# Raw Bass kernel for a full DLRM forward pass: searchsorted offsets, staircase embedding pooling, bottom MLP, pairwise interaction and top MLP on five engine streams

A Trainium2 kernel in raw Bass, reviewed for correctness before it was run.

## The reference

~~~python
import numpy as np
import jax
import jax.numpy as jnp
def _softmax(x, axis=-1):
    return jax.nn.softmax(x, axis=axis)
def _gelu(x):
    return jax.nn.gelu(x, approximate=True)
def _silu(x):
    return jax.nn.silu(x)
def _sigmoid(x):
    return jax.nn.sigmoid(x)
def _layernorm(x, axis=-1, eps=1e-05):
    m = jnp.mean(x, axis=axis, keepdims=True)
    v = jnp.var(x, axis=axis, keepdims=True)
    return (x - m) / jnp.sqrt(v + eps)
def _scatter_add(tgt, idx, src, axis=0):
    return tgt.at[idx].add(src)
def _segment_sum(src, seg, n):
    return jax.ops.segment_sum(src, seg, n)
kernel_name = 'mk_rec_standalone_d1_rec_r8_165e10'
def setup_inputs(seed: int=0):
    np.random.seed(seed)
    _w = jnp.asarray
    def _rec_inputs():
        import jax
        import jax.numpy as jnp
        _rk = jax.random.key(seed)
        r_dense_x = -0.00338568 + 1.0005 * jax.random.normal(jax.random.fold_in(_rk, 1), (2048, 13), jnp.float32)
        r_sparse_off = jax.random.randint(jax.random.fold_in(_rk, 2), (26, 2048), 0, 2048, jnp.int32)
        return (r_dense_x, r_sparse_off)
    r_dense_x, r_sparse_off = _rec_inputs()
    def _L0_rec_setup():
        import jax, jax.numpy as jnp
        import numpy as np
        NUM_SPARSE = 26
        EMB_ROWS = 12500
        D = 64
        B = 2048
        NUM_DENSE = 13
        NUM_FEA = NUM_SPARSE + 1
        def _emb_bag_sum(table, idx, off):
            seg = jnp.searchsorted(off, jnp.arange(idx.shape[0]), side='right') - 1
            return jax.ops.segment_sum(table[idx], seg, num_segments=off.shape[0])
        def _forward(dense_x, sparse_off, sparse_idx, emb_tables, W_bot0, b_bot0, W_bot1, b_bot1, W_bot2, b_bot2, W_top0, b_top0, W_top1, b_top1, W_top2, b_top2):
            x = jax.nn.relu(dense_x @ W_bot0 + b_bot0)
            x = jax.nn.relu(x @ W_bot1 + b_bot1)
            x = jax.nn.relu(x @ W_bot2 + b_bot2)
            pooled = jax.vmap(_emb_bag_sum)(emb_tables, sparse_idx, sparse_off)
            T = jnp.concatenate([x[:, None, :], jnp.transpose(pooled, (1, 0, 2))], axis=1)
            Z = jnp.einsum('bik,bjk->bij', T, T)
            li, lj = np.triu_indices(NUM_FEA, k=1)
            z = jnp.concatenate([x, Z[:, li, lj]], axis=1)
            y = jax.nn.relu(z @ W_top0 + b_top0)
            y = jax.nn.relu(y @ W_top1 + b_top1)
            y = y @ W_top2 + b_top2
            return jax.nn.sigmoid(y[:, 0])
        key = jax.random.key(seed)
        ks = jax.random.split(key, 12)
        inp = {}
        inp['dense_x'] = jax.random.normal(ks[0], (B, NUM_DENSE), dtype=jnp.float32)
        inp['sparse_off'] = jnp.tile(jnp.arange(B, dtype=jnp.int64)[None, :], (NUM_SPARSE, 1))
        inp['sparse_idx'] = jax.random.randint(ks[1], (NUM_SPARSE, B), 0, EMB_ROWS, dtype=jnp.int64)
        inp['emb_tables'] = jax.random.uniform(ks[2], (NUM_SPARSE, EMB_ROWS, D), dtype=jnp.float32, minval=-0.01, maxval=0.01)
        def lin(k, fan_in, fan_out):
            lim = (6.0 / (fan_in + fan_out)) ** 0.5
            return jax.random.uniform(k, (fan_in, fan_out), dtype=jnp.float32, minval=-lim, maxval=lim)
        inp['W_bot0'] = lin(ks[3], NUM_DENSE, 512)
        inp['b_bot0'] = jnp.zeros((512,), jnp.float32)
        inp['W_bot1'] = lin(ks[4], 512, 256)
        inp['b_bot1'] = jnp.zeros((256,), jnp.float32)
        inp['W_bot2'] = lin(ks[5], 256, D)
        inp['b_bot2'] = jnp.zeros((D,), jnp.float32)
        inter = NUM_FEA * (NUM_FEA - 1) // 2 + D
        inp['W_top0'] = lin(ks[6], inter, 512)
        inp['b_top0'] = jnp.zeros((512,), jnp.float32)
        inp['W_top1'] = lin(ks[7], 512, 256)
        inp['b_top1'] = jnp.zeros((256,), jnp.float32)
        inp['W_top2'] = lin(ks[8], 256, 1)
        inp['b_top2'] = jnp.zeros((1,), jnp.float32)
        return inp
    _L0_rec_all = _L0_rec_setup()
    _L0_rec_in = {k: v for k, v in _L0_rec_all.items() if k in ('sparse_idx', 'emb_tables', 'W_bot0', 'b_bot0', 'W_bot1', 'b_bot1', 'W_bot2', 'b_bot2', 'W_top0', 'b_top0', 'W_top1', 'b_top1', 'W_top2', 'b_top2')}
    del _L0_rec_all
    return {'r_dense_x': r_dense_x, 'r_sparse_off': r_sparse_off, 'L0_rec_sparse_idx': _L0_rec_in['sparse_idx'], 'L0_rec_emb_tables': _L0_rec_in['emb_tables'], 'L0_rec_W_bot0': _L0_rec_in['W_bot0'], 'L0_rec_b_bot0': _L0_rec_in['b_bot0'], 'L0_rec_W_bot1': _L0_rec_in['W_bot1'], 'L0_rec_b_bot1': _L0_rec_in['b_bot1'], 'L0_rec_W_bot2': _L0_rec_in['W_bot2'], 'L0_rec_b_bot2': _L0_rec_in['b_bot2'], 'L0_rec_W_top0': _L0_rec_in['W_top0'], 'L0_rec_b_top0': _L0_rec_in['b_top0'], 'L0_rec_W_top1': _L0_rec_in['W_top1'], 'L0_rec_b_top1': _L0_rec_in['b_top1'], 'L0_rec_W_top2': _L0_rec_in['W_top2'], 'L0_rec_b_top2': _L0_rec_in['b_top2']}
def reference(r_dense_x, r_sparse_off, L0_rec_sparse_idx, L0_rec_emb_tables, L0_rec_W_bot0, L0_rec_b_bot0, L0_rec_W_bot1, L0_rec_b_bot1, L0_rec_W_bot2, L0_rec_b_bot2, L0_rec_W_top0, L0_rec_b_top0, L0_rec_W_top1, L0_rec_b_top1, L0_rec_W_top2, L0_rec_b_top2):
    import jax
    import jax.numpy as jnp
    def _L0_rec_ref(dense_x, sparse_off, sparse_idx, emb_tables, W_bot0, b_bot0, W_bot1, b_bot1, W_bot2, b_bot2, W_top0, b_top0, W_top1, b_top1, W_top2, b_top2):
        import jax, jax.numpy as jnp
        import numpy as np
        NUM_SPARSE = 26
        EMB_ROWS = 12500
        D = 64
        B = 2048
        NUM_DENSE = 13
        NUM_FEA = NUM_SPARSE + 1
        def _emb_bag_sum(table, idx, off):
            seg = jnp.searchsorted(off, jnp.arange(idx.shape[0]), side='right') - 1
            return jax.ops.segment_sum(table[idx], seg, num_segments=off.shape[0])
        def _forward(dense_x, sparse_off, sparse_idx, emb_tables, W_bot0, b_bot0, W_bot1, b_bot1, W_bot2, b_bot2, W_top0, b_top0, W_top1, b_top1, W_top2, b_top2):
            x = jax.nn.relu(dense_x @ W_bot0 + b_bot0)
            x = jax.nn.relu(x @ W_bot1 + b_bot1)
            x = jax.nn.relu(x @ W_bot2 + b_bot2)
            pooled = jax.vmap(_emb_bag_sum)(emb_tables, sparse_idx, sparse_off)
            T = jnp.concatenate([x[:, None, :], jnp.transpose(pooled, (1, 0, 2))], axis=1)
            Z = jnp.einsum('bik,bjk->bij', T, T)
            li, lj = np.triu_indices(NUM_FEA, k=1)
            z = jnp.concatenate([x, Z[:, li, lj]], axis=1)
            y = jax.nn.relu(z @ W_top0 + b_top0)
            y = jax.nn.relu(y @ W_top1 + b_top1)
            y = y @ W_top2 + b_top2
            return jax.nn.sigmoid(y[:, 0])
        return _forward(dense_x, sparse_off, sparse_idx, emb_tables, W_bot0, b_bot0, W_bot1, b_bot1, W_bot2, b_bot2, W_top0, b_top0, W_top1, b_top1, W_top2, b_top2)
    y = _L0_rec_ref(r_dense_x, r_sparse_off, L0_rec_sparse_idx, L0_rec_emb_tables, L0_rec_W_bot0, L0_rec_b_bot0, L0_rec_W_bot1, L0_rec_b_bot1, L0_rec_W_bot2, L0_rec_b_bot2, L0_rec_W_top0, L0_rec_b_top0, L0_rec_W_top1, L0_rec_b_top1, L0_rec_W_top2, L0_rec_b_top2)
    return y
_drawn_inputs = setup_inputs
def setup_inputs(seed=0):
    import zlib
    import numpy as np
    out = dict(_drawn_inputs(seed))
    spreads = {'L0_rec_b_bot0': (0.0, 0.8),
     'L0_rec_b_bot1': (0.0, 0.8),
     'L0_rec_b_bot2': (0.0, 2.0),
     'L0_rec_b_top0': (0.0, 0.467),
     'L0_rec_b_top1': (0.0, 0.8)}
    factors = {'r_dense_x': 6.814,
     'L0_rec_emb_tables': 8.0,
     'L0_rec_W_bot0': 6.688,
     'L0_rec_W_bot1': 5.025,
     'L0_rec_W_bot2': 5.611,
     'L0_rec_W_top2': 3.123}
    for name, (base, spread) in spreads.items():
        noise = np.random.default_rng([zlib.crc32(name.encode()), seed]).standard_normal(out[name].shape)
        drawn = base * np.exp(spread * noise) if base else spread * noise
        out[name] = jnp.asarray(drawn.astype(out[name].dtype))
    for name, factor in factors.items():
        out[name] = (out[name] * factor).astype(out[name].dtype)
    return out
~~~

## The kernel

A first version; none has passed the check yet.

The kernel runs the whole recommendation forward pass in one launch with hand-placed semaphores. It turns the unsorted offsets into monotone thresholds equivalent to the binary search, and counts them with one-hot matmuls to get each position's bag. It then pools each table along a 31-step staircase of position blocks against bag blocks. Gathers, one-hot masks, pooling matmuls, transposes and the bottom MLP overlap across engines. Grams of four bags per matmul then feed the top MLP, with SBUF and PSUM regions reused from phase to phase.

~~~python
from contextlib import ExitStack
import concourse.bass as bass
from concourse import mybir
F32 = mybir.dt.float32
BF16 = mybir.dt.bfloat16
F16 = mybir.dt.float16
I32 = mybir.dt.int32
ALU = mybir.AluOpType
ACT = mybir.ActivationFunctionType
AX = mybir.AxisListType
P = 128
T = 26
FEA = T + 1
ROWS = 12500
D = 64
B = 2048
NB = B // P
HALF = B // 2
STEPS = 2 * NB - 1
DENSE, H0, H1 = 13, 512, 256
Y0, Y1 = 512, 256
CH = 512
NCH = B // CH
QUAD = 4
NJ = (T + QUAD - 1) // QUAD
FPAD = 32
GB = 64
NG = GB // QUAD
BANK = 512
def build(nc, off, idx, tables, xT, Wb0, bb0, Wb1, bb1, Wb2, bb2, Wt0, bt0, Wt1, bt1, Wt2, bt2, out):
    with ExitStack() as ctx:
        def sb(name, shape, dt=F32):
            return ctx.enter_context(nc.sbuf_tensor(name, shape, dt))
        def sem(name):
            return ctx.enter_context(nc.semaphore(name))
        featT = sb("featT", [P, FEA * HALF])
        zs = sb("zs", [P, NJ * B])
        wt0 = sb("wt0", [P, NJ, Y0])
        N0, N1, N2 = H0, H0 // P * H1, H1 // P * D
        HID0, HID1 = H0 // P * CH, H1 // P * CH
        work = sb("work", [P, N0 + N1 + N2 + HID0 + HID1])
        idx_all = sb("idx_all", [P, (T + 2) * NB], I32)
        idx_slot = sb("idx_slot", [P, 2, NB], I32)
        seg = sb("seg", [P, T * NB])
        iota_bag = sb("iota_bag", [P, B], F16)
        ident = sb("ident", [P, P])
        zeros = sb("zeros", [P, BANK], BF16)
        bias = sb("bias", [P, 16])
        cb0, cb1, cb2, ct0, ct1, ct2 = 0, 4, 6, 7, 11, 13
        staged = work[:, 0:2 * GB * FPAD].rearrange("p (a b f) -> p a b f", a=2, b=GB)
        wb0 = work[0:DENSE, 0:N0]
        wb1 = work[:, N0:N0 + N1].rearrange("p (k n) -> p k n", n=H1)
        wb2 = work[:, N0 + N1:N0 + N1 + N2].rearrange("p (k n) -> p k n", n=D)
        hid0 = work[:, N0 + N1 + N2:N0 + N1 + N2 + HID0].rearrange("p (m c) -> p m c", c=CH)
        hid1 = work[:, N0 + N1 + N2 + HID0:].rearrange("p (m c) -> p m c", c=CH)
        y_out = featT[0:1, 0:B]
        wt1 = featT[:, B:B + Y0 // P * Y1].rearrange("p (k n) -> p k n", n=Y1)
        wt2 = featT[:, 2 * B:2 * B + Y1 // P]
        top0 = featT[:, 3 * B:3 * B + Y0 // P * CH].rearrange("p (m c) -> p m c", c=CH)
        top1 = featT[:, 4 * B:4 * B + Y1 // P * CH].rearrange("p (m c) -> p m c", c=CH)
        TN = T * NB
        lt_hi = work[:, 0:TN * NB // 2].bitcast(BF16).rearrange("p (c t h) -> p c t h", c=NB, t=T)
        small = wt0[:, :, :].rearrange("p n y -> p (n y)")
        thr_i = small[:, 0:TN].bitcast(I32)
        lo_i = small[:, TN:2 * TN].bitcast(I32)
        hi_i = small[:, 2 * TN:3 * TN].bitcast(I32)
        lo_f = small[:, 3 * TN:4 * TN]
        hi_f = small[:, 4 * TN:5 * TN]
        idx_raw = small[:, 5 * TN:6 * TN].bitcast(I32)
        idx_base = small[:, 6 * TN:7 * TN].bitcast(I32)
        tiny = small[:, 7 * TN:8 * TN]
        iota_h = tiny[:, 0:16]
        iota_l = tiny[:, 16:80].bitcast(BF16)
        ones = tiny[:, 80:144].bitcast(BF16)
        pick_last = tiny[:, 144:144 + STEPS]
        iota_s = tiny[:, 176:177]
        iota_k = tiny[0:STEPS, 180:196]
        k_of_step = tiny[0:STEPS, 200:200 + T]
        k_int = tiny[0:T, 228:260].bitcast(I32)
        end_i = thr_i[0:STEPS, :]
        end_b = lo_i[0:STEPS, :]
        end_f = hi_f[0:STEPS, :]
        end_m = lo_f[0:STEPS, :]
        passed = small[0:STEPS, 5 * TN:6 * TN]
        at = [0]
        def part(n):
            at[0] += n
            return zs[:, at[0] - n:at[0]]
        rows = part(2 * NB * D).rearrange("p (a r) -> p a r", a=2)
        x_sb = part(B)[0:DENSE, :]
        member = part(STEPS * P).rearrange("p (s b) -> p s b", b=P)
        pooled = part(2 * NB * D).rearrange("p (a r) -> p a r", a=2)
        thr = part(B + 1)[0:T, :]
        k_row = thr[0:1, 0:T * 32].bitcast(I32)
        eq_hi = zs[:, 2 * NB * D + B:2 * NB * D + B + TN * NB // 2].bitcast(BF16)
        eq_hi = eq_hi.rearrange("p (c t h) -> p c t h", c=NB, t=T)
        thr_raw = zs[0:T, (NJ - 1) * B:NJ * B].bitcast(I32)
        off0 = sb("off0", [T, 1])
        ge_flat = featT[:, HALF:FEA * HALF].bitcast(BF16)
        ge_lo = ge_flat.rearrange("p (t c l) -> p t c l", t=T, c=NB)
        ps = ctx.enter_context(nc.psum_tensor("ps", [P, 8 * BANK], F32))
        def bank(n, k=1):
            return ps[:, n * BANK:(n + k) * BANK]
        off_in, idx_in, w_in, x_in = sem("off_in"), sem("idx_in"), sem("w_in"), sem("x_in")
        top_in = sem("top_in")
        consts_ready = sem("consts_ready")
        pool_step = sem("pool_step")
        dve_step = sem("dve_step")
        idx_ready = sem("idx_ready")
        thr_ready = sem("thr_ready")
        thr_turned = sem("thr_turned")
        hot_ready = sem("hot_ready")
        counts_ready = sem("counts_ready")
        seg_ready = sem("seg_ready")
        ends_ready = sem("ends_ready")
        ksteps_ready = sem("ksteps_ready")
        ksteps_turned = sem("ksteps_turned")
        kint_ready = sem("kint_ready")
        krow_in = sem("krow_in")
        slot_ready = sem("slot_ready")
        rows_in = [sem("rows_in_a"), sem("rows_in_b")]
        member_ready = sem("member_ready")
        member_used = sem("member_used")
        acc_read = sem("acc_read")
        turned = sem("turned")
        turned_read = sem("turned_read")
        mlp_made = sem("mlp_made")
        mlp_read = sem("mlp_read")
        pads_ready = sem("pads_ready")
        staged_ready = sem("staged_ready")
        gram_made = sem("gram_made")
        gram_act = sem("gram_act")
        gram_dve = sem("gram_dve")
        top_made = sem("top_made")
        top_read = sem("top_read")
        out_done = sem("out_done")
        pool_held, dve_held, pe_held = sem("pool_held"), sem("dve_held"), sem("pe_held")
        block = ctx.enter_context(nc.Block())
        def stair_registers(engine_type, t):
            _, ks = nc.values_load_multi_w_load_instructions(
                k_row[0:1, bass.ds(t * 32, STEPS)], engines=(engine_type,), min_val=0, max_val=NB - 1,
                skip_runtime_bounds_check_because="k is a count of at most 15 blocks")
            return [nc.s_assert_within(k, max(0, s - NB + 1), min(NB - 1, s), skip_runtime_bounds_check_because="the staircase stays within the blocks")
                    for s, k in enumerate(ks)]
        def gram_share(eng, copy, cs, done):
            with eng.Fori(0, HALF // GB) as mb:
                for half in range(2):
                    eng.wait_ge(gram_made, 2 * mb + half + 5)
                    prod = bank(4 * half, 4).rearrange("p (g j) -> p g j", g=NG)
                    for c in cs:
                        for m in range(QUAD):
                            n = NJ if 1 + m + QUAD * (NJ - 1) < FEA else NJ - 1
                            src = prod[32 * c:32 * c + 32, :, c * FEA + 1 + m:c * FEA + 2 + m + QUAD * (n - 1):QUAD]
                            z = zs[32 * m:32 * m + 32, :].rearrange("p (n b) -> p n b", n=NJ)
                            z = z[:, 0:n, bass.ds(half * HALF + c + mb * GB, NG, QUAD)]
                            last = copy(z.rearrange("p n g -> p g n"), src)
                    last.then_inc(done, 1)
        @block.sync
        def _(sp):
            sp.dma_start(idx_raw, idx).then_inc(idx_in, 16)
            sp.dma_start(thr_raw, off).then_inc(off_in, 16)
            sp.dma_start(x_sb[:, :], xT).then_inc(x_in, 16)
            for col, vec, n, w in ((cb0, bb0, H0, P), (cb1, bb1, H1, P), (cb2, bb2, D, D),
                                   (ct0, bt0, Y0, P), (ct1, bt1, Y1, P), (ct2, bt2, 1, 1)):
                sp.dma_start(bias[0:w, col:col + n // w], vec).then_inc(w_in, 16)
            sp.wait_ge(counts_ready, 1)
            sp.dma_start(wb0, Wb0).then_inc(x_in, 16)
            sp.dma_start(wb1, Wb1.rearrange("(k p) n -> p k n", p=P)).then_inc(x_in, 16)
            sp.dma_start(wb2, Wb2.rearrange("(k p) n -> p k n", p=P)).then_inc(x_in, 16)
            sp.wait_ge(kint_ready, 1)
            sp.dma_start(k_row[0:1, :].rearrange("a (t s) -> a t s", t=T), k_int).then_inc(krow_in, 16)
            sp.wait_ge(krow_in, 16)
            sp.dma_start(wt0[:, :, :], Wt0).then_inc(top_in, 16)
            sp.wait_ge(staged_ready, HALF // GB)
            sp.dma_start(wt1, Wt1.rearrange("(k p) n -> p k n", p=P)).then_inc(top_in, 16)
            sp.dma_start(wt2, Wt2).then_inc(top_in, 16)
            sp.wait_ge(top_read, NCH * 7)
            sp.dma_start(out, y_out[0:1, :]).then_inc(out_done, 16)
            sp.wait_ge(out_done, 16)
        W_IN = 6 * 16
        @block.gpsimd
        def _(pool):
            g = nc.gpsimd
            g.iota(idx_base, [[ROWS, T], [0, NB]], base=0, channel_multiplier=0).then_inc(consts_ready, 1)
            g.memset(ident[:, :], 0.0).then_inc(pool_step, 1)
            g.memset(pick_last, 0.0).then_inc(pool_step, 1)
            pool.wait_ge(pool_step, 2)
            g.affine_select(out=ident[:, :], in_=ident[:, :], compare_op=ALU.not_equal, fill=1.0, base=0,
                            pattern=[[-1, P]], channel_multiplier=1).then_inc(consts_ready, 1)
            g.affine_select(out=pick_last, in_=pick_last, compare_op=ALU.not_equal, fill=1.0, base=-(P - 1),
                            pattern=[[0, STEPS]], channel_multiplier=1).then_inc(consts_ready, 1)
            g.iota(iota_l, [[1, P]], base=0, channel_multiplier=0,
                   allow_small_or_imprecise_dtypes=True).then_inc(consts_ready, 1)
            g.iota(iota_h, [[1, NB]], base=0, channel_multiplier=0,
                   allow_small_or_imprecise_dtypes=True).then_inc(consts_ready, 1)
            g.iota(iota_bag[:, :], [[1, B]], base=0, channel_multiplier=0,
                   allow_small_or_imprecise_dtypes=True).then_inc(consts_ready, 1)
            g.iota(iota_s, [[0, 1]], base=0, channel_multiplier=1,
                   allow_small_or_imprecise_dtypes=True).then_inc(consts_ready, 1)
            g.iota(iota_k, [[1, NB]], base=0, channel_multiplier=0,
                   allow_small_or_imprecise_dtypes=True).then_inc(consts_ready, 1)
            g.memset(ones, 1.0).then_inc(consts_ready, 1)
            g.memset(zeros[:, :], 0.0).then_inc(consts_ready, 1)
            table_rows = tables.rearrange("t r d -> (t r) d")
            with pool.Fori(0, T // 2) as it:
                for par in range(2):
                    pool.wait_ge(slot_ready, 2 * it + par + 1)
                    pool.sem_inc(pool_held, 1)
                    for k in range(NB):
                        g.indirect_dma_start(
                            rows[:, par, k * D:(k + 1) * D], None, table_rows,
                            bass.IndirectOffsetOnAxis(ap=idx_slot[:, par, k:k + 1], axis=0),
                        ).then_inc(rows_in[par], 16)
            pool.wait_ge(pads_ready, 1)
            pool.wait_ge(turned_read, T + 1)
            by_bag = featT[:, :].rearrange("p (f b) -> p f b", f=FEA)
            with pool.Fori(0, HALF // GB // 2) as mb2:
                for slot in range(2):
                    pool.wait_ge(gram_made, 4 * mb2 + 2 * slot + 2)
                    g.tensor_copy(staged[:, slot, :, 0:FEA],
                                  by_bag[:, :, bass.ds(mb2 * (2 * GB) + slot * GB, GB)].rearrange("p f b -> p b f"),
                                  ).then_inc(staged_ready, 1)
        CONSTS = 10
        @block.vector
        def _(dve):
            v = nc.vector
            chain = [0]
            def link(ins):
                chain[0] += 1
                ins.then_inc(dve_step, 1)
                dve.wait_ge(dve_step, chain[0])
            dve.wait_ge(idx_in, 16)
            dve.wait_ge(consts_ready, 1)
            v.memset(idx_all[:, T * NB:], 0)
            v.tensor_tensor(idx_all[:, 0:T * NB], idx_raw, idx_base, ALU.add).then_inc(idx_ready, 1)
            dve.wait_ge(off_in, 16)
            v.memset(thr[:, 0:1], 0.0)
            v.memset(thr[:, B:B + 1], float(B))
            v.tensor_copy(off0[:, :], thr_raw[:, 0:1])
            link(v.tensor_copy(thr[:, 1:B], thr_raw[:, 1:B]))
            s = B // 2
            while s:
                n = B // (2 * s)
                mid = thr[:, s:s + (n - 1) * 2 * s + 1:2 * s]
                left = thr[:, 0:(n - 1) * 2 * s + 1:2 * s]
                right = thr[:, 2 * s:2 * s + (n - 1) * 2 * s + 1:2 * s]
                link(v.tensor_tensor(mid, mid, left, ALU.max))
                link(v.tensor_tensor(mid, mid, right, ALU.min))
                s //= 2
            link(v.tensor_scalar(off0[:, :], off0[:, :], 0.0, None, ALU.max))
            v.tensor_tensor(thr[:, 0:1], off0[:, :], thr[:, 1:2], ALU.min).then_inc(thr_ready, 1)
            dve.wait_ge(consts_ready, CONSTS)
            dve.wait_ge(thr_turned, 1)
            link(v.tensor_copy(thr_i, bank(0)[:, 0:T * NB]))
            link(v.tensor_scalar(lo_i, thr_i, P - 1, None, ALU.bitwise_and))
            link(v.tensor_scalar(hi_i, thr_i, 7, None, ALU.arith_shift_right))
            link(v.tensor_copy(lo_f, lo_i))
            link(v.tensor_copy(hi_f, hi_i))
            hi_b = hi_f.rearrange("p (c t h) -> p c t h", c=NB, h=1).broadcast_to([P, NB, T, NB])
            io_b = iota_h.rearrange("p (a b h) -> p a b h", a=1, b=1).broadcast_to([P, NB, T, NB])
            v.tensor_tensor(eq_hi, hi_b, io_b, ALU.is_equal)
            v.tensor_tensor(lt_hi, hi_b, io_b, ALU.is_lt)
            with dve.Fori(0, T) as t:
                for c in range(NB):
                    last = v.tensor_scalar(
                        ge_flat[:, bass.ds(t * (NB * P) + c * P, P)],
                        iota_l, lo_f[:, bass.ds(t + c * T, 1)], None, ALU.is_ge)
                last.then_inc(hot_ready, 1)
            dve.wait_ge(counts_ready, 1)
            v.tensor_scalar(seg[:, :], bank(1)[:, 0:T * NB], -1.0, None, ALU.add).then_inc(seg_ready, 1)
            dve.wait_ge(ends_ready, 1)
            link(v.tensor_scalar(end_i, bank(2)[0:STEPS, 0:T * NB], 0.0, None, ALU.max))
            link(v.tensor_scalar(end_b, end_i, 7, None, ALU.arith_shift_right))
            link(v.tensor_copy(end_f, end_b))
            link(v.tensor_tensor(end_m.rearrange("p (t k) -> p t k", t=T),
                                 end_f.rearrange("p (t k) -> p t k", t=T),
                                 iota_k.rearrange("p (t k) -> p t k", t=1).broadcast_to([STEPS, T, NB]), ALU.add))
            link(v.tensor_scalar(passed, end_m, iota_s[0:STEPS, :], None, ALU.is_lt))
            v.tensor_reduce(k_of_step, passed.rearrange("p (t k) -> p t k", t=T)[:, :, 0:NB - 1],
                            AX.X, ALU.add).then_inc(ksteps_ready, 1)
            dve.wait_ge(ksteps_turned, 1)
            v.memset(k_int, 0).then_inc(dve_step, 1)
            chain[0] += 1
            dve.wait_ge(dve_step, chain[0])
            v.tensor_copy(k_int[:, 0:STEPS], bank(3)[0:T, 0:STEPS]).then_inc(kint_ready, 1)
            dve.wait_ge(krow_in, 16)
            with dve.Fori(0, T // 2) as it:
                for par in range(2):
                    t = 2 * it + par
                    ks = stair_registers(mybir.EngineType.DVE, t)
                    for s in range(STEPS):
                        if s % 8 == 0:
                            dve.wait_ge(member_used, t * STEPS + min(s + 8, STEPS))
                            dve.sem_inc(dve_held, 1)
                        v.tensor_scalar(member[:, s, :], iota_bag[:, bass.ds((s - ks[s]) * P, P)],
                                        seg[:, bass.ds(t * NB + ks[s], 1)], None,
                                        ALU.is_equal).then_inc(member_ready, 1)
            dve.wait_ge(mlp_read, 7 * NCH + 1)
            v.memset(work[:, 0:2 * GB * FPAD], 0.0).then_inc(pads_ready, 1)
            gram_share(dve, v.tensor_copy, (2, 3), gram_dve)
        @block.scalar
        def _(act):
            a = nc.scalar
            def hand_indices(par, t):
                a.copy(idx_slot[:, par, :], idx_all[:, bass.ds(t * NB, NB)]).then_inc(slot_ready, 1)
            def mlp_chunk(c, half):
                n = c + (2 * half)
                for i in range(7):
                    act.wait_ge(mlp_made, 7 * n + i + 1)
                    src = bank(6 + i % 2)
                    if i < 4:
                        a.activation(hid0[:, i, :], src, ACT.Relu, bias=bias[:, cb0 + i:cb0 + i + 1]).then_inc(mlp_read, 1)
                    elif i < 6:
                        a.activation(hid1[:, i - 4, :], src, ACT.Relu,
                                     bias=bias[:, cb1 + i - 4:cb1 + i - 3]).then_inc(mlp_read, 1)
                    else:
                        a.activation(zs[D:P, bass.ds((NJ - 1) * B + half * HALF + c * CH, CH)], src[0:D, :],
                                     ACT.Relu, bias=bias[0:D, cb2:cb2 + 1])
                        a.activation(featT[D * half:D * half + D, bass.ds(c * CH, CH)], src[0:D, :],
                                     ACT.Relu, bias=bias[0:D, cb2:cb2 + 1]).then_inc(mlp_read, 1)
            def table(par, t):
                act.wait_ge(member_used, t * STEPS + 2 * STEPS)
                a.copy(pooled[:, par, :].rearrange("p (j h d) -> p h j d", h=2, d=D),
                       bank(2 * par, 2).rearrange("p (h j d) -> p h j d", h=2, d=D)).then_inc(acc_read, 1)
                hand_indices(par, t + 2)
                act.wait_ge(turned, t + 1)
                a.copy(featT[:, bass.ds((t + 1) * HALF, HALF)], bank(4, 2)).then_inc(turned_read, 1)
            act.wait_ge(idx_ready, 1)
            hand_indices(0, 0)
            hand_indices(1, 1)
            act.wait_ge(w_in, W_IN)
            act.wait_ge(kint_ready, 1)
            act.wait_ge(krow_in, 16)
            for half in range(2):
                with act.Fori(0, 2) as c:
                    mlp_chunk(c, half)
                    for par in range(2):
                        table(par, 4 * half + 2 * c + par)
            with act.Fori(4, T // 2) as it:
                for par in range(2):
                    table(par, 2 * it + par)
            gram_share(act, a.copy, (0, 1), gram_act)
            with act.Fori(0, NCH) as c:
                for i in range(6):
                    act.wait_ge(top_made, 7 * c + i + 1)
                    if i < 4:
                        a.activation(top0[:, i, :], bank(i), ACT.Relu, bias=bias[:, ct0 + i:ct0 + i + 1]).then_inc(top_read, 1)
                    else:
                        a.activation(top1[:, i - 4, :], bank(i), ACT.Relu,
                                     bias=bias[:, ct1 + i - 4:ct1 + i - 3]).then_inc(top_read, 1)
                act.wait_ge(top_made, 7 * c + 7)
                a.activation(y_out[0:1, bass.ds(c * CH, CH)], bank(6)[0:1, :], ACT.Sigmoid,
                             bias=bias[0:1, ct2:ct2 + 1]).then_inc(top_read, 1)
        @block.tensor
        def _(pe):
            mm = nc.tensor.matmul
            pe.sem_inc(member_used, STEPS)
            pe.sem_inc(acc_read, 2)
            pe.sem_inc(turned_read, 1)
            pe.sem_inc(mlp_read, 1)
            pe.sem_inc(gram_made, 4)
            pe.sem_inc(gram_act, 2)
            pe.sem_inc(gram_dve, 2)
            pe.wait_ge(consts_ready, CONSTS)
            pe.wait_ge(thr_ready, 1)
            for c in range(NB):
                last = nc.tensor.transpose(bank(0)[:, c * T:(c + 1) * T], thr[:, c * P:(c + 1) * P], ident[0:T, 0:T])
            last.then_inc(thr_turned, 1)
            pe.wait_ge(hot_ready, 1)
            for c in range(NB):
                mm(bank(1)[:, 0:T * NB], ones, lt_hi[:, c, :, :].rearrange("p t h -> p (t h)"),
                   start=(c == 0), stop=False, skip_group_check=True)
            for t in range(T):
                pe.wait_ge(hot_ready, t + 1)
                for c in range(NB):
                    last = mm(bank(1)[:, t * NB:(t + 1) * NB], ge_lo[:, t, c, :], eq_hi[:, c, t, :],
                              start=False, stop=(c == NB - 1), skip_group_check=True)
            last.then_inc(counts_ready, 1)
            pe.wait_ge(seg_ready, 1)
            mm(bank(2)[0:STEPS, 0:T * NB], pick_last, seg[:, :], start=True, stop=True).then_inc(ends_ready, 1)
            pe.wait_ge(ksteps_ready, 1)
            nc.tensor.transpose(bank(3)[0:T, 0:STEPS], k_of_step, ident[0:STEPS, 0:STEPS]).then_inc(ksteps_turned, 1)
            pe.wait_ge(krow_in, 16)
            def mlp_chunk(c, half):
                n7 = 7 * c + 14 * half
                for i in range(7):
                    pe.wait_ge(mlp_read, n7 + (1, 1, 2, 3, 5, 5, 7)[i])
                    if i < 4:
                        pe.sem_inc(pe_held, 1)
                    dst = bank(6 + i % 2)
                    if i < 4:
                        mm(dst, wb0[:, i * P:(i + 1) * P], x_sb[:, bass.ds(half * HALF + c * CH, CH)],
                           start=True, stop=True).then_inc(mlp_made, 1)
                    elif i < 6:
                        for k in range(H0 // P):
                            last = mm(dst, wb1[:, k, (i - 4) * P:(i - 3) * P], hid0[:, k, :],
                                      start=(k == 0), stop=(k == H0 // P - 1))
                        last.then_inc(mlp_made, 1)
                    else:
                        for k in range(H1 // P):
                            last = mm(dst[0:D, :], wb2[:, k, :], hid1[:, k, :], start=(k == 0), stop=(k == H1 // P - 1))
                        last.then_inc(mlp_made, 1)
            def table(par, it, t):
                ks = stair_registers(mybir.EngineType.PE, t)
                pe.wait_ge(acc_read, t + 1)
                for h in range(2):
                    mm(bank(2 * par + h), zeros[:, 0:P], zeros[:, :], start=True, stop=False, skip_group_check=True)
                pe.wait_ge(rows_in[par], 256 * it + 256)
                for s in range(STEPS):
                    pe.wait_ge(member_ready, t * STEPS + s + 1)
                    last = mm(ps[:, bass.ds(2 * par * BANK + (s - ks[s]) * D, D)], member[:, s, :],
                              rows[:, par, bass.ds(ks[s] * D, D)], start=False, stop=(s == STEPS - 1),
                              skip_group_check=True).then_inc(member_used, 1)
                pe.wait_ge(turned_read, t + 1)
                pe.wait_ge(acc_read, t + 3)
                for j in range(NB // 2):
                    last = nc.tensor.transpose(bank(4, 2)[:, j * P:(j + 1) * P], pooled[:, par, j * P:(j + 1) * P], ident[:, :])
                last.then_inc(turned, 1)
            pe.wait_ge(x_in, 64)
            pe.wait_ge(w_in, W_IN)
            for half in range(2):
                with pe.Fori(0, 2) as c:
                    mlp_chunk(c, half)
                    for par in range(2):
                        table(par, 2 * half + c, 4 * half + 2 * c + par)
            with pe.Fori(4, T // 2) as it:
                for par in range(2):
                    table(par, it, 2 * it + par)
            pe.wait_ge(turned_read, T + 1)
            with pe.Fori(0, HALF // GB // 2) as mb2:
                for slot in range(2):
                    pe.wait_ge(staged_ready, 2 * mb2 + slot + 1)
                    for half in range(2):
                        pe.wait_ge(gram_act, 4 * mb2 + 2 * slot + half + 1)
                        pe.wait_ge(gram_dve, 4 * mb2 + 2 * slot + half + 1)
                        for gr in range(NG):
                            four = staged[D * half:D * half + D, slot, QUAD * gr:QUAD * gr + QUAD, :]
                            last = mm(bank(4 * half, 4)[:, gr * P:gr * P + QUAD * FEA],
                                      four.rearrange("p b f -> p (b f)"), four[:, :, 0:FEA], start=True, stop=True)
                        last.then_inc(gram_made, 1)
            pe.wait_ge(top_in, 48)
            pe.wait_ge(gram_act, 2 * HALF // GB + 2)
            pe.wait_ge(gram_dve, 2 * HALF // GB + 2)
            with pe.Fori(0, NCH) as c:
                for i in range(7):
                    if i < 4:
                        for n in range(NJ):
                            last = mm(bank(i), wt0[:, n, i * P:(i + 1) * P], zs[:, bass.ds(n * B + c * CH, CH)],
                                      start=(n == 0), stop=(n == NJ - 1))
                    elif i < 6:
                        pe.wait_ge(top_read, 7 * c + 4)
                        for k in range(Y0 // P):
                            last = mm(bank(i), wt1[:, k, (i - 4) * P:(i - 3) * P], top0[:, k, :],
                                      start=(k == 0), stop=(k == Y0 // P - 1))
                    else:
                        pe.wait_ge(top_read, 7 * c + 6)
                        for k in range(Y1 // P):
                            last = mm(bank(i)[0:1, :], wt2[:, k:k + 1], top1[:, k, :], start=(k == 0),
                                      stop=(k == Y1 // P - 1))
                    last.then_inc(top_made, 1)
_INS = ["off", "idx", "tables", "xT", "Wb0", "bb0", "Wb1", "bb1", "Wb2", "bb2", "Wt0", "bt0", "Wt1", "bt1", "Wt2", "bt2"]
def kernel(r_dense_x, r_sparse_off, L0_rec_sparse_idx, L0_rec_emb_tables, L0_rec_W_bot0, L0_rec_b_bot0,
           L0_rec_W_bot1, L0_rec_b_bot1, L0_rec_W_bot2, L0_rec_b_bot2, L0_rec_W_top0, L0_rec_b_top0,
           L0_rec_W_top1, L0_rec_b_top1, L0_rec_W_top2, L0_rec_b_top2):
    import numpy as np
    import concourse.bacc as bacc
    from concourse.bass_utils import run_bass_kernel_spmd as run
    def column(vec, w):
        return np.ascontiguousarray(np.asarray(vec).reshape(-1, w).T)
    w0 = np.asarray(L0_rec_W_top0)
    wt0 = np.zeros((P, NJ, Y0), w0.dtype)
    row = D
    for i in range(FEA):
        for j in range(i + 1, FEA):
            wt0[32 * ((j - 1) % QUAD) + i, (j - 1) // QUAD] = w0[row]
            row += 1
    wt0[D:P, NJ - 1] = w0[0:D]
    data = {
        "off": np.asarray(r_sparse_off),
        "idx": np.ascontiguousarray(np.asarray(L0_rec_sparse_idx).reshape(T, NB, P).transpose(2, 0, 1).reshape(P, T * NB)),
        "tables": np.asarray(L0_rec_emb_tables),
        "xT": np.ascontiguousarray(np.asarray(r_dense_x).T),
        "Wb0": np.asarray(L0_rec_W_bot0), "bb0": column(L0_rec_b_bot0, P),
        "Wb1": np.asarray(L0_rec_W_bot1), "bb1": column(L0_rec_b_bot1, P),
        "Wb2": np.asarray(L0_rec_W_bot2), "bb2": column(L0_rec_b_bot2, D),
        "Wt0": wt0, "bt0": column(L0_rec_b_top0, P),
        "Wt1": np.asarray(L0_rec_W_top1), "bt1": column(L0_rec_b_top1, P),
        "Wt2": column(L0_rec_W_top2, P), "bt2": column(L0_rec_b_top2, 1),
    }
    nc = bacc.Bacc("TRN2", target_bir_lowering=False, num_devices=1)
    args = [nc.dram_tensor(n, data[n].shape, mybir.dt.from_np(data[n].dtype), kind="ExternalInput").ap() for n in _INS]
    out = nc.dram_tensor("out", (1, B), F32, kind="ExternalOutput").ap()
    build(nc, *args, out)
    result = run(nc, [data], core_ids=[0])
    return result.results[0]["out"].reshape(B)
~~~

## The check

The check is the build for the chip, then a run in the instruction-level simulator with its race detector on. The run must end, and the outputs must be finite and agree with the reference within bounds. The ways it can end:

A. it passes
B. a data race: two accesses to the same memory (SBUF, PSUM or DRAM) that nothing orders, a PSUM bank conflict among them
C. a semaphore race: a wait that different increments can meet, or an increment or clear that is not ordered with a wait and can change what the wait sees
D. deadlock or hang: instructions wait on each other for ever, whether the build finds the cycle, the simulator stops, or the run times out
E. NaN or inf turns up in an output or on the way
F. wrong values: finite, but they differ from the reference by more than the check allows
G. a read of memory that was never written or still holds another tile's data, or an access out of bounds
H. the build refuses the kernel: no space, an operand or instruction that the hardware rules do not allow, or a check of the builder such as low-precision accumulation
I. the chip stops the program with an error

## The review, before the run

**Offsets.** The reference's binary search runs on an unsorted array. The loop from `s = B // 2` clamps each midpoint between its ancestors, which reproduces the search. `thr[:, 0:1]` becomes `min(max(off0, 0), thr[1])`, which yields the -1 case, and -1 matches no bag. Counting `hi < h` plus `hi == h and lo <= l` is exact, with 0/1 bf16 operands and fp32 sums.

**Staircase.** `k_of_step` counts blocks 0..14 with `end_b + k < s`. So k stays within max(0, s-15)..min(15, s), as asserted, and the bag block `s - k` stays in 0..15. At s=30 both are 15.

**Space.** The SBUF tensors total about 210.5 KB per partition, against about 208 KiB (about 212,800 bytes) usable (the Trainium skill's SBUF page). In `zs`, `thr` ends at column 12161 and `thr_raw` starts at 12288. `eq_hi` (4096..7424) lies inside `member` and is dead after `counts_ready`. The `wt0` load overwrites all scratch, but only after `krow_in`, when `k_int` and the constants have been consumed.

**Table loop counts.**
- `member_used` starts at 31. DVE waits for `31t + min(s+8, 31)`, which is exactly the previous table's use of those slots. ACT waits for `31t + 62`, which is all uses of table t.
- `acc_read` starts at 2. PE waits t+1 before zeroing, covering the read of t-2, and t+3 before transposing.
- `turned_read` starts at 1. The t+1 wait frees banks 4 and 5.
- `rows_in[par]` is waited only at full totals of 256 per table. The next gathers on that slot follow `hand_indices(par, t + 2)`, after PE has finished with the rows. Slots 26 and 27 read the zeroed tail of `idx_all`.

**MLP.** The waits `(1, 1, 2, 3, 5, 5, 7)` with an initial 1 cover both banks' reads, `hid0` (5) and `hid1` (7). All 28 reads plus 1 make 29, which the pad memset awaits.

**Gram.** With n = 2·mb2 + slot, Pool waits for 2n+2, the readers for 2n+half+5, and PE for 2n+half+1 on both `gram_act` and `gram_dve`. All agree with the initial 4, 2 and 2. The last wait is 34 = 2 + 32. The two halves use different row tiles and disjoint banks. Single-shot `start=True` groups sharing a bank are safe, since only bits are cleared. The largest column read is 107 of 108, and the lhsT padding is zero.

**Top.** At i=6 PE waits for `7c + 6`, so banks 0–5 are free for the next chunk. `wt1` enters `featT` only after 16 staged copies. The output DMA waits for 28.

**Same-engine order.** Dependent DVE steps go through `link`, or through a round trip by PE. Pool's in-place selects wait for `pool_step` 2.

**Initial increments.** PE adds to semaphores that ACT also increments. Each ACT increment follows a PE signal, so the two are ordered.

**Initialisation.** `zeros` matmuls cover both accumulator banks. `zs` is filled by seven column blocks on partitions 0–63, and by six blocks plus the dense vector on 64–127. `wt0` is zero for unused pairs.

**Least trusted place.** `gram_share` lets ACT and DVE work unordered. They read the same PSUM banks in different quadrants, which the Trainium skill's PSUM page permits. They write `zs` columns interleaved by four: b mod 4 in {0,1} against {2,3}. These are disjoint element by element, but a detector that works on bounding ranges or whole banks would object.

Next come builder-dependent points:
- 31 live registers per table;
- the `[1,26,32]` from `[26,32]` DMA;
- the 3-D `four[:, :, 0:FEA]` operand against a flat output;
- `bass.ds(..., NG, QUAD)`, whose last element is 2047 but whose rounded-up end would be 2051;
- accumulation groups whose `stop` reaches only the second bank, covered by `skip_group_check`.

No line shown contradicts any of these.

Chances: A 46%, B 13%, C 4%, D 6%, E 2%, F 7%, G 4%, H 16%, I 2%.

Forecast: A

## The result

The version passed the check.

## Why

The pass means the build accepted the kernel, the run ended, the race detector raised nothing, and the outputs agreed. No earlier try and no run with a part left out is shown. The reasons below are therefore read from the code; the slips are not run.

**Pooling accumulation.** Each table's two banks are opened by a matmul of `zeros` over all 512 columns with `start=True`. The 31 staircase matmuls then use `start=False`. The Trainium skill's PSUM page says that a starting matmul clears the written-bits of its whole bank on the quadrants it writes. If every staircase matmul used `start=True`, a second step on the same bag block would overwrite the sum of the first instead of adding to it. The 64 columns from `(s - ks[s]) * D` end at 1024 at most, and 64 divides 512, so no output straddles a bank.

**Staircase.** Block k is used from step `end_b(k-1)+k` to `end_b(k)+k`, so its bag blocks run from the previous block's end to its own. The slice `[:, :, 0:NB - 1]` limits the count to 15.

**Exactness.** `iota_bag` is fp16 and ends at 2047, which fp16 holds exactly; bf16 would merge neighbouring bag numbers. Table row numbers stay below 325,000 and are held and added as int32.

**Table loop.** `member_used` starts at 31. DVE's `t * STEPS + min(s + 8, STEPS)` waits, for table 1 and s = 0, for 39, which is eight uses by table 0. ACT's `t * STEPS + 2 * STEPS` means every use of table t. A start one too high would let DVE overwrite a mask before its last use. `rows_in[par]` is awaited only at 256, 512 and so on, with sixteen gathers of 16 each. The next gathers need `slot_ready`, which ACT raises only after PE has used the current rows. No partial count is ever trusted.

**PSUM reuse.** `acc_read` starts at 2, so `t + 1` covers the read of table t-2, the previous user of that bank pair. `t + 3` covers table t's own copy. `turned_read` at `t + 1` frees banks 4 and 5. The MLP thresholds `(1, 1, 2, 3, 5, 5, 7)` free banks 6 and 7, and ensure that `hid0` and `hid1` are complete before use.

**Gram phase.** ACT takes bags 0 and 1 of each four, on partitions 0–63; DVE takes bags 2 and 3, on 64–127. They share banks but not quadrants. Their `zs` columns differ modulo 4. PE waits for both `gram_act` and `gram_dve` before it reuses a half's banks. Waiting for only one would let it write under the other reader.

**Overlaid scratch.** `wt0` is loaded after `krow_in`, when `k_int` has been read and everything else in that region has been consumed. Bottom weights replace `lt_hi` after `counts_ready`. `wt1` and `wt2` enter `featT` after all 16 staged copies. Loading `wt1` earlier would corrupt features not yet staged.

**Coverage.** `zs` partitions 0–63 receive seven gram blocks. Partitions 64–127 receive six, and the dense vector fills the seventh.

The result does not settle how much error margin the outputs had. It also cannot show which of these waits could be loosened without harm.

## On a chip

The Trainium skill's VectorE page reports stale reads where an instruction reads what the instruction just before it on the same engine wrote, with no semaphore between them. Some writes here, such as ACT's dense activation into `zs`, carry no increment of their own and rely on a later instruction of the same engine; the simulator pass does not show how the chip treats that. Speed, too, is open, since nothing shown measures it.

## The review in hindsight

The forecast was right. Its main support was putting real numbers into each wait: the initial value PE adds, plus the increments per trip. That was done for `member_used`, `acc_read`, `turned_read`, `mlp_read` and the gram semaphores.

`gram_share` was named as the least trusted place, and it was closed by quadrants and by columns modulo 4. The remaining doubt, that a detector "that works on bounding ranges or whole banks would object", could not be settled from the code; the result shows no objection. The same holds for the builder-dependent points, such as the 31 registers and the rounded-up slice end.

There are two gaps. The numerics cover the 0/1 counting operands but never ask whether the fp16 `iota_bag` holds every bag number exactly. It does, up to 2047, but that needed a line. The increment-less dense write into `zs` was also left undiscussed.

## What to carry to other kernels

In a hand-synchronised kernel, write down for each semaphore its starting value, its increments per trip, and which earlier use each threshold proves finished. When many small matmuls accumulate into one PSUM bank in an order known only at run time, open the bank once over all the columns and partitions in use, then accumulate without `start`. Where two engines read one bank side by side, check that they keep to different 32-partition quadrants. Wait on a semaphore shared by several DMAs in flight together only at their full total.
